# A change to a kernel

A Trainium2 kernel in raw Bass. Each change is traced through the code before it is run; then its result is given, and at the end why.

## The inputs

From the reference program:

~~~python
kernel_name = 'mk_conv_seq_d1_conv_nhwc64_566d78'
_drawn_inputs = setup_inputs
def setup_inputs(seed: int = 0):
    np.random.seed(seed)
    _w = jnp.asarray
    def _rec_inputs():
        import jax
        import jax.numpy as jnp
        _gk = jax.random.key(seed)
        x = 7.22e-05 + 1 * jax.random.normal(jax.random.fold_in(_gk, 1), (8, 128, 128, 64), jnp.float32)
        return x
    x = _rec_inputs()
    def _L0_conv_setup():
        import jax, jax.numpy as jnp
        import numpy as np
        KR = 3
        def _neighborhood(x):
            B, H, W, C = x.shape
            xp = jnp.pad(x, ((0, 0), (1, 1), (1, 1), (0, 0)))
            views = [xp[:, 1 + i:1 + i + H, 1 + j:1 + j + W, :] for i in (-1, 0, 1) for j in (-1, 0, 1)]
            return jnp.stack(views, axis=3)
        def _conv(x, w, b):
            return jax.lax.conv_general_dilated(x, w, window_strides=(1, 1), padding='SAME', dimension_numbers=('NHWC', 'HWIO', 'NHWC')) + b
        key = jax.random.key(seed)
        ks = jax.random.split(key, 10)
        B, H, W, D = (8, 128, 128, 64)
        g = lambda k, shape, fan: jax.random.normal(k, shape, jnp.float32) * np.float32(1.0 / np.sqrt(fan))
        return {'x': jax.random.normal(ks[0], (B, H, W, D), jnp.float32), 'Q_P': g(ks[1], (D, D), D), 'K_P': g(ks[2], (D, D), D), 'V_P': g(ks[3], (D, D), D), 'ff1_kernel': g(ks[4], (3, 3, D, D), 9 * D), 'ff1_bias': jax.random.normal(ks[5], (D,), jnp.float32) * 0.01, 'ff2_kernel': g(ks[6], (3, 3, D, 2 * D), 9 * D), 'ff2_bias': jax.random.normal(ks[7], (2 * D,), jnp.float32) * 0.01, 'ff3_kernel': g(ks[8], (3, 3, 2 * D, D), 9 * 2 * D), 'ff3_bias': jax.random.normal(ks[9], (D,), jnp.float32) * 0.01}
    _L0_conv_all = _L0_conv_setup()
    _L0_conv_in = {k: v for k, v in _L0_conv_all.items() if k in ('Q_P', 'K_P', 'V_P', 'ff1_kernel', 'ff1_bias', 'ff2_kernel', 'ff2_bias', 'ff3_kernel', 'ff3_bias', )}
    del _L0_conv_all
    return {
        "x": x,
        "L0_conv_Q_P": _L0_conv_in["Q_P"],
        "L0_conv_K_P": _L0_conv_in["K_P"],
        "L0_conv_V_P": _L0_conv_in["V_P"],
        "L0_conv_ff1_kernel": _L0_conv_in["ff1_kernel"],
        "L0_conv_ff1_bias": _L0_conv_in["ff1_bias"],
        "L0_conv_ff2_kernel": _L0_conv_in["ff2_kernel"],
        "L0_conv_ff2_bias": _L0_conv_in["ff2_bias"],
        "L0_conv_ff3_kernel": _L0_conv_in["ff3_kernel"],
        "L0_conv_ff3_bias": _L0_conv_in["ff3_bias"],
    }
def setup_inputs(seed=0):
    import zlib
    import numpy as np
    out = dict(_drawn_inputs(seed))
    spreads = {}
    factors = {'L0_conv_ff1_bias': 21.716, 'L0_conv_ff2_bias': 8.0, 'L0_conv_ff3_bias': 8.0}
    for name, (base, spread) in spreads.items():
        noise = np.random.default_rng([zlib.crc32(name.encode()), seed]).standard_normal(out[name].shape)
        drawn = base * np.exp(spread * noise) if base else spread * noise
        out[name] = jnp.asarray(drawn.astype(out[name].dtype))
    for name, factor in factors.items():
        out[name] = (out[name] * factor).astype(out[name].dtype)
    return out
~~~

## The kernel

This version passes the check below. Parts that the changes do not touch are left out, as marked.

~~~python
from contextlib import ExitStack
import concourse.bass as bass
from concourse import mybir
import numpy as np
F32 = mybir.dt.float32
F32R = mybir.dt.float32r
BF16 = mybir.dt.bfloat16
ALU = mybir.AluOpType
ACT = mybir.ActivationFunctionType
AX_X = mybir.AxisListType.X
IMAGES, H, W, C = 8, 128, 128, 64
PAIRS = IMAGES // 2
BAND = 8
BANDS = H // BAND
STEPS = BANDS + 1
ALL_STEPS = PAIRS * STEPS
PATCH = 8
HALO = PATCH + 2
KEYS = HALO * HALO
PATCHES = W // PATCH
GROUP = 4
GROUPS = PATCHES // GROUP
HALF = PATCHES // 2
# ... lines 24 to 31 stand in the diff
FULL = slice(0, 128)
LOWER, UPPER = slice(0, C), slice(C, 128)
STREAMS = (2, 1, 0, 3)
# ... lines 35 to 46 stand in the diff
    return (0, 1) if k == DRAIN else (0, RP)
def pairs3(k):
# ... lines 49 to 53 left out
def build(nc, x_bands, x_keys, qt2, kt, vbd, w1, w2, w3, b1, b2, b3, window, eye, eye16, out):
    with ExitStack() as ctx:
        def sb(name, shape, dt):
            return ctx.enter_context(nc.sbuf_tensor(name, shape, dt))
        def pb(name, shape):
            return ctx.enter_context(nc.psum_tensor(name, shape, F32))
        def sem(name):
            return ctx.enter_context(nc.semaphore(name))
# ... lines 62 to 67 left out
        w2l = sb("w2l", [128, 4, 4, 128], F32R)
# ... lines 69 to 80 left out
        rq = sb("rq", [128, PATCHES, C], F32)
        negmax = sb("negmax", [128, GROUPS, GROUP], F32)
        expsum = sb("expsum", [128, GROUPS, GROUP], F32)
# ... lines 84 to 90 stand in the diff
        m2_sb = sb("m2_sb", [128, 2, RP, 2, WT], F32)
        size = RP * 2 * W
# ... lines 93 to 103 left out
        raws = []
# ... lines 105 to 107 left out
            at += n
        half1 = work[:, at:at + 512].rearrange("c (i s n) -> c i s n", i=2, s=2)
# ... lines 110 to 118 stand in the diff
        w2_stage = sem("w2_stage")
        w3_stage = sem("w3_stage")
        w_ready = sem("w_ready")
        zeroed = sem("zeroed")
        pool_zeroed = sem("pool_zeroed")
        qk_done = sem("qk_done")
        qk_ready = sem("qk_ready")
        xc_in = sem("xc_in")
        xk_in = sem("xk_in")
        xr_in = sem("xr_in")
        r_done = [sem(f"r{i}_done") for i in range(2)]
        xs_in = sem("xs_in")
        v_done = sem("v_done")
        r_ready = sem("r_ready")
        scores_done = sem("scores_done")
        max_done = sem("max_done")
        exp_done = sem("exp_done")
        inv_done = sem("inv_done")
        prob_ready = sem("prob_ready")
        turned = sem("turned")
        probt_ready = sem("probt_ready")
        mixed = sem("mixed")
        y_ready = sem("y_ready")
        t_ready = sem("t_ready")
# ... lines 143 to 145 left out
        phase_begun = sem("phase_begun")
        act_read = sem("act_read")
        dve_read = sem("dve_read")
        sum_done = sem("sum_done")
        relu_done = sem("relu_done")
        dt_done = sem("dt_done")
        du_high = sem("du_high")
        du_low = sem("du_low")
        d_done = {CONV1: sem("du_done"), ODD: sem("dodd_done"), EVEN: sem("deven_done")}
        out_ready = sem("out_ready")
        sent = sem("sent")
        t_kept = sem("t_kept")
        u_kept = sem("u_kept")
        v_kept = sem("v_kept")
# ... lines 160 to 177 stand in the diff
            return G * ACT_READS + (which + 1 + ACT_READS - ACT_READS * behind - (1 if G is FINAL else 0))
        def middle_read(G, which, behind=0):
            n = {CONV1: 1, CONV3: 3, ODD: 5, EVEN: 6}[which]
            return G * DVE_READS + (n + DVE_READS - DVE_READS * behind - (2 if G is FINAL else 0))
        def outer_read(G, which, behind=0):
            n = {CONV1: 2, CONV3: 4, ODD: 7, EVEN: 8}[which]
            return G * DVE_READS + (n + DVE_READS - DVE_READS * behind - (2 if G is FINAL else 0))
        def relus(G, which, behind=0):
            return G * RELUS + ({CONV1: 1, ODD: 2, EVEN: 3}[which] - RELUS * behind)
# ... lines 187 to 193 stand in the diff
            wait(stage, 1)
            engine.tensor_tensor(mid[:, 0], half, g1, ALU.add)
# ... lines 196 to 219 left out
        def _(sp):
# ... lines 221 to 225 left out
            def load_xc(b):
                sp.dma_start(xc[:], x_bands[b]).then_inc(xc_in, 16)
            def load_xs(b):
                for rows, image in ((LOWER, UPPER), (UPPER, LOWER)):
                    sp.dma_start(xs[rows], x_bands[b][image, 1:1 + BAND, 1 + W // 2:1 + W]).then_inc(xs_in, 16)
            def load_xk(b):
                sp.dma_start(xk[:], x_keys[b]).then_inc(xk_in, 16)
            def load_xr(b):
                for i in range(2):
                    for odd, rows in ((i, LOWER), (1 - i, UPPER)):
                        sp.dma_start(xr[rows, :, i],
                                     x_bands[b][i * C:i * C + C, 1 + odd:1 + BAND:2, 1:1 + W]).then_inc(xr_in, 16)
            def keep(to, at, par, lo):
                for i, rows, image in ((0, FULL, FULL), (1, LOWER, UPPER), (1, UPPER, LOWER)):
                    sp.dma_start(kept[rows, to, at:at + 2, i],
                                 tf[image, par, lo:lo + 2, i, 1:1 + W]).then_inc(carried, 16)
            def keep_first(to, par):
                keep(to, 2, par, 0)
            def keep_last(to, par):
                keep(to, 0, par, 2)
            load_xc(0)
# ... lines 247 to 266 stand in the diff
                sp.wait_ge(out_ready, G + 1)
                first = (G + p) * RP
                if k == 1:
                    to = slots[:, bass.ds(first - RP, 12)].rearrange("c (n s) i w -> c n s i w", s=6)[:, :, 0:2]
                    sp.dma_start(to, sums[CONV3].rearrange("c (n s) i w -> c n s i w", n=2)).then_inc(sent, 16)
# ... lines 272 to 296 stand in the diff
                    sp.dma_start(t[:, 0:1].bitcast(F32), t[:, RP:RP + 1].bitcast(F32)).then_inc(u_kept, 16)
            schedule(sp, step)
            store(FINAL, PAIRS - 1, LAST)
            sp.wait_ge(sent, 16 * (FINAL + 2))
# ... lines 301 to 315 stand in the diff
                near, far = xc[:, 1:1 + BAND, 1:65], xs[:]
# ... lines 317 to 323 stand in the diff
            banks = [[both[:, n, 0:GROUP * KEYS].rearrange("q (a n) -> q a n", n=KEYS) for n in range(2)]
                     for both in score_banks]
            def masks(half):
                mask = window_sb[:].rearrange("q (o n) -> q o n", o=1).broadcast_to([128, GROUP, KEYS])
                for n, swap in ((0, False), (1, True)):
                    for rows in (LOWER, UPPER):
                        to = (UPPER if rows is LOWER else LOWER) if swap else rows
                        nc.tensor.matmul(banks[half][n][to], eye16_sb[rows, rows], mask[rows], start=True, stop=False)
            def scores(b, half):
                for a in range(GROUP):
                    for n, swap in ((0, False), (1, True)):
                        patch = half * HALF + n * GROUP + a
                        for rows in (LOWER, UPPER):
                            to = (UPPER if rows is LOWER else LOWER) if swap else rows
                            mm = nc.tensor.matmul(banks[half][n][to, a], rq[rows, patch],
                                                  xc[rows, :, patch * PATCH:patch * PATCH + HALO],
# ... lines 340 to 347 stand in the diff
                        last = nc.tensor.transpose(score_banks[half][0:KEYS, n, a * C:(a + 1) * C],
                                                   prob[rows, 2 * half + a // GROUP, a % GROUP], eye_sb[rows, rows])
                        if a == HALF - 1:
                            last.then_inc(turned, 1)
            def mix(b, half):
                if half == 0:
                    pe.wait_ge(xk_in, b * 16 + 16)
                pe.wait_ge(probt_ready, b * 2 + (half + 1))
                for a in range(HALF):
                    patch = half * HALF + a
                    for i, image in enumerate((LOWER, UPPER)):
# ... lines 359 to 366 stand in the diff
                    for i, image in ((1, UPPER), (0, LOWER)):
                        to = UPPER if odd != i else LOWER
                        bank = far_banks[to, i].rearrange("c (a r s) -> c a r s", r=RP, s=PATCH)
                        mm = nc.tensor.matmul(bank, v_sb[image, image], moving[image, :, odd::2], start=True, stop=True)
                        mm.then_inc(v_done, 1)
            def tap1(k, i, m, n, rows, o, s, start, stop):
# ... lines 373 to 375 left out
                bank = conv_banks[:, i if m in (1, 2) else 2 + i]
                mm = nc.tensor.matmul(bank[(LOWER, UPPER)[o], n * 256 + lo * 64:n * 256 + hi * 64],
                                      w1f[i][rows, m, s, o * C:o * C + C], dt[rows, lo + s:hi + s, m, i],
# ... lines 379 to 394 stand in the diff
                for n, m in enumerate((0, 3) if outer else (2, 1)):
                    for i, rows, o in ((0, LOWER, 0), (0, UPPER, 1), (1, UPPER, 0), (1, LOWER, 1)):
# ... lines 397 to 407 stand in the diff
                bank = conv_banks[:, bank_of(CONV3, j)]
                def tap(odd, s, start, stop):
                    rows, source = (LOWER, UPPER)[odd], (dodd, deven)[s % 2]
# ... lines 411 to 428 left out
            def tap2(k, which, j, rows, s, w, d, start, stop):
                lo, hi = pairs2(k)
                spans = [(lo, hi)]
                if k == 0 and (which, rows) == (EVEN, LOWER) and s == 0:
                    spans = [(0, 1), (2, RP)]
# ... lines 434 to 444 stand in the diff
                    pe.wait_ge(du_high, G * 2 + 1)
# ... lines 446 to 459 stand in the diff
                pe.wait_ge(du_low, G * 2 + (j // 2 + 1))
                for s in range(2):
# ... lines 462 to 474 left out
            pe.wait_ge(const_in, 16 * 9)
            nc.tensor.matmul(near_banks[:, 0, 0:C], qt_sb[:], kt_sb[:], start=True, stop=True).then_inc(qk_done, 1)
# ... lines 477 to 565 stand in the diff
        def _(act):
            def exps(b, g):
                act.wait_ge(max_done, b * GROUPS + (g + 1))
                for a in range(GROUP):
                    last = nc.scalar.activation(prob[:, g, a], score_banks[g // 2][:, g % 2, a * KEYS:(a + 1) * KEYS],
                                                ACT.Exp, bias=negmax[:, g, a:a + 1],
                                                accum_out=expsum[:, g, a:a + 1])
                last.then_inc(exp_done, 1)
            def keep_y(b, half):
                act.wait_ge(mixed, b * 2 + (half + 1))
                nc.scalar.copy(y[:, half * HALF:half * HALF + HALF],
                               near_banks[:, half].rearrange("c (a n) -> c a n", n=C)).then_inc(y_ready, 1)
# ... lines 578 to 584 stand in the diff
                               score_banks[half][0:KEYS].rearrange("n i (a q) -> n i a q", q=C)).then_inc(probt_ready, 1)
            def keep_u2(G, k):
                lo, hi = pairs1(k)
                act.wait_ge(conv1_done, G * 8 + 4)
                act.wait_ge(dve_read, middle_read(G, ODD, 1))
                nc.scalar.copy(m2_sb[:, 0, lo:hi].rearrange("c s i w -> c i s w"),
                               conv_banks[:, 0:2, lo * 64:hi * 64].rearrange("c i (s w) -> c i s w",
                                                                             w=WT)).then_inc(act_read, 1)
            def keep_m2(G, k, which):
                lo, hi = pairs(which, k)
                act.wait_ge(tile_done, filled(G, which, 0))
                if which == CONV3:
# ... lines 597 to 603 stand in the diff
                act.wait_ge(d_done[CONV1], parts(G, 1, 1))
                lo, hi = pairs1(k)
                to = relued[CONV1]
                rows = LOWER if k == DRAIN else FULL
# ... lines 608 to 621 left out
            def u_high(G, k, part):
                act.wait_ge(d_done[CONV1], parts(G, part))
                if part == 0:
                    act.wait_ge(u_kept, G * 32 + 32)
                streams, n = PARTS[part], new_slots(CONV1, k)
# ... lines 627 to 668 stand in the diff
            schedule(act, step)
            keep_m2(FINAL, LAST, CONV3)
        @block.vector
        def _(dve):
            def max_scores(b, g):
                dve.wait_ge(scores_done, b * 8 + (4 * (g // 2) + 4))
                nc.vector.tensor_reduce(negmax[:, g],
                                        score_banks[g // 2][:, g % 2, 0:GROUP * KEYS].rearrange("q (a n) -> q a n",
                                                                                                n=KEYS),
                                        AX_X, ALU.max, negate=True).then_inc(max_done, 1)
            def scale(b, g):
                dve.wait_ge(exp_done, b * GROUPS + (g + 1))
                nc.vector.reciprocal(expinv[:, g], expsum[:, g]).then_inc(inv_done, 1)
                dve.wait_ge(inv_done, b * GROUPS + (g + 1))
                inv = expinv[:, g].rearrange("q (a o) -> q a o", o=1).broadcast_to([128, GROUP, KEYS])
                nc.vector.tensor_tensor(prob[:, g], prob[:, g], inv, ALU.mult).then_inc(prob_ready, 1)
# ... lines 685 to 701 left out
            def transform(to, src, slots, part, done):
                if part == 0:
                    x1, x2 = (src[:, 0:slots, :, c:c + W - 1:2] for c in (1, 2))
                    nc.vector.tensor_tensor(to[:, 0:slots, 2], x2, x1, ALU.subtract)
                    nc.vector.tensor_tensor(to[:, 0:slots, 1], x1, x2, ALU.add).then_inc(done, 1)
                else:
                    x0, x2 = (src[:, 0:slots, :, c:c + W].rearrange("c s i (w m) -> c m s i w", m=2) for c in (0, 2))
                    outer = to[:, 0:slots, 0:4:3].rearrange("c s m i w -> c m s i w")
                    nc.vector.tensor_tensor(outer, x0, x2, ALU.subtract).then_inc(done, 1)
            def t_inputs(G, b, par, part):
                if part == 0:
# ... lines 713 to 718 stand in the diff
                streams, n = PARTS[part], new_slots(CONV1, k)
                nc.vector.tensor_tensor(dul[:, 1:n + 1, streams], du[:, 0:n, streams],
# ... lines 721 to 727 stand in the diff
                dve.wait_ge(tile_done, filled(G, which, 1))
                if which == CONV3:
                    dve.wait_ge(sent, G * 16 + 16)
                if which == CONV3:
                    nc.vector.scalar_tensor_tensor(left, m1, bias[:, 2:3], m2, ALU.add, ALU.add)
                    nc.vector.scalar_tensor_tensor(right, m1, bias[:, 2:3], m2, ALU.add,
                                                   ALU.subtract).then_inc(dve_read, 1)
# ... lines 735 to 759 left out
            def outer3(G, k):
                lo, hi = pairs3(k)
                dve.wait_ge(tile_done, filled(G, CONV3, 3))
                dve.wait_ge(dve_read, middle_read(G, CONV3))
                for n in range(2):
                    m = conv_banks[:, bank_of(CONV3, 2 + n)].rearrange("c (s i w) -> c s i w", i=2, w=WT)[:, lo:hi]
                    o = sums[CONV3][:, lo:hi, :, n::2]
                    last = nc.vector.tensor_tensor(o, m, o, ALU.add)
# ... lines 768 to 774 stand in the diff
                nc.vector.tensor_tensor(both, m03, both, ALU.add).then_inc(dve_read, 1)
            def inputs(G, k, which, part, behind=0):
                if part == 0:
                    dve.wait_ge(relu_done, relus(G, which, behind))
                    if which != CONV1:
                        dve.wait_ge(v_kept, G * 32 + (32 - 32 * behind))
                transform(d_new[which], relued[which], new_slots(which, k), part, d_done[which])
# ... lines 782 to 785 left out
                    nc.vector.memset(tf[:, i, :, :, c:c + 1], 0.0)
# ... lines 787 to 846 stand in the diff
                    for which in (ODD, EVEN):
# ... lines 848 to 854 left out
        def _(pool):
# ... lines 856 to 863 left out
            for i, (credit, n) in enumerate((
                    (act_read, ACT_READS), (dve_read, DVE_READS), (d_done[CONV1], 2), (d_done[ODD], 2),
                    (d_done[EVEN], 2), (sent, 32), (t_kept, 16), (u_kept, 32), (pool_zeroed, 1))):
                nc.gpsimd.memset(credits[:, i:i + 1], 0.0).then_inc(credit, n)
            pool.wait_ge(w_in, 80)
            whole_weights(nc.gpsimd, pool.wait_ge, raws[3], w3f, half3, w3_stage).then_inc(w_ready, 1)
def kernel(**inputs):
    import concourse.bacc as bacc
    from concourse.bass_utils import run_bass_kernel_spmd
# ... lines 873 to 887 left out
    w1 = np.zeros((128, 2, 3, 128), f32)
    w2 = np.zeros((128, 4, 3, 128), f32)
    w3 = np.zeros((128, 4, 3, 128), f32)
# ... lines 891 to 938 left out
~~~

## The check

Each version is built for the chip and then run in the instruction-level simulator with its race detector on. The run must end, and the outputs must be finite and agree with the reference within bounds. A version can fail by a data race, a semaphore race, a deadlock, NaN or inf, wrong values, a read of memory that it has not written, or a refusal by the build. The simulator fills memory that was never written with NaN and refuses most reads of bytes that still belong to an earlier tile.

## Change 1, to the kernel above

~~~diff
--- before.py
+++ after.py
@@ -24,8 +24,8 @@
 WP = W + 2
 WT = W // 2
 RP = BAND // 2
-LOADS = PAIRS * BANDS + 3
 RUN = PAIRS * BANDS
+LOADS = RUN + 1
 FINAL = RUN + 1
 DRAIN, LAST = BANDS, BANDS + 1
 NEG = -3.0e38
@@ -35,12 +35,12 @@
 PARTS = (slice(1, 3), slice(0, 4, 3))
 CONV1, CONV3, ODD, EVEN = range(4)
 FILLS = 12
-ORDER3 = (0, 2, 1, 3)
 ACT_READS, DVE_READS, RELUS = 4, 8, 3
 def fill_of(which, j):
     return j if which == CONV3 else 4 + 2 * j + (which == EVEN)
 def bank_of(which, j):
-    return ORDER3.index(j) if which == CONV3 else 2 * (which == EVEN) + j % 2
+    return j if which == CONV3 else 2 * j + (which == EVEN)
+V, MIX, ASK = 1, 2, 3
 def pairs1(k):
     return (0, 1) if k == DRAIN else (0, RP)
 def pairs2(k):
@@ -84,7 +84,7 @@
         expinv = sb("expinv", [128, GROUPS, GROUP], F32)
         prob = sb("prob", [128, GROUPS, GROUP, KEYS], F32)
         probt = sb("probt", [KEYS, 2, 2, HALF, C], F32)
-        y = rq
+        y = sb("y", [128, PATCHES, C], F32)
         tf = sb("tf", [128, 2, RP, 2, WP], F32)
         kept = sb("kept", [128, 2, RP, 2, W], F32)
         relued = {w: sb(f"relued{w}", [128, RP, 2, WP], F32) for w in (CONV1, ODD, EVEN)}
@@ -110,9 +110,12 @@
         half2, half3 = (work[:, at + n:at + n + 512].rearrange("c (s n) -> c s n", s=4) for n in (512, 1024))
         w2_mid = dodd[:].rearrange("c s m i w -> c (s m i w)")[:, 0:1024].rearrange("c (m s n) -> c m s n", m=2, s=4)
         conv_banks = pb("conv_banks", [128, 4, 512])
-        near_banks = pb("near_banks", [128, 2, 512])
-        far_banks = pb("far_banks", [128, 2, 512])
+        side_banks = pb("side_banks", [128, 4, 512])
+        near_banks, far_banks = side_banks[:, 0:2], side_banks[:, 2:4]
+        r_banks = conv_banks[:, 2:4]
         score_banks = (near_banks, far_banks)
+        def conv2_bank(which, j):
+            return (conv_banks if j < 2 else side_banks)[:, bank_of(which, j % 2)]
         const_in = sem("const_in")
         w_in = sem("w_in")
         w1_stage = [sem(f"w1{i}_stage") for i in range(2)]
@@ -160,18 +163,21 @@
         carried = sem("carried")
         block = ctx.enter_context(nc.Block())
         def schedule(eng, step):
-            def pair(p):
+            def pair(p, last=False):
                 g0 = p * BANDS
-                step(g0 + 1, p, 1, g0 + 2, 0, True)
-                with eng.Fori(0, (BANDS - 2) // 2) as h:
+                step(g0 + 1, p, 1, g0 + 2, 0, ASK)
+                with eng.Fori(0, (BANDS - 2) // 2 - (2 if last else 0)) as h:
                     for j in range(2):
-                        step(g0 + h * 2 + (2 + j), p, 2 + j, g0 + h * 2 + (3 + j), 1 - j, True)
-            step(0, None, 0, 1, 1, True)
+                        step(g0 + h * 2 + (2 + j), p, 2 + j, g0 + h * 2 + (3 + j), 1 - j, ASK)
+            step(0, None, 0, 1, 1, ASK)
             with eng.Fori(0, PAIRS - 1) as p:
                 pair(p)
-                step(p * BANDS + BANDS, p, 0, p * BANDS + (BANDS + 1), 1, True)
-            pair(PAIRS - 1)
-            step(RUN, PAIRS - 1, DRAIN, RUN, 0, False)
+                step(p * BANDS + BANDS, p, 0, p * BANDS + (BANDS + 1), 1, ASK)
+            pair(PAIRS - 1, True)
+            for n, att in enumerate((ASK, MIX, V, 0)):
+                G = RUN - 4 + n
+                step(G, PAIRS - 1, 2 + n % 2, G + 1, 1 - n % 2, att)
+            step(RUN, PAIRS - 1, DRAIN, RUN, 0, 0)
         def filled(G, which, j):
             return G * FILLS + (fill_of(which, j) + 1)
         def act_reads(G, which, behind=0):
@@ -187,7 +193,7 @@
         def parts(G, part, behind=0):
             return G * 2 + (part + 1 + 2 - 2 * behind)
         def carries(k, b):
-            return b * 96 + (48 if k == DRAIN else -48)
+            return b * 96 - {DRAIN: 0, LAST: 96}.get(k, 48)
         def split_weights(engine, wait, raw, wh, wl, mid, half, stage):
             g0, g1, g2 = (raw[:, :, t] for t in range(3))
             engine.tensor_tensor(half, g0, g2, ALU.add).then_inc(stage, 1)
@@ -247,20 +253,18 @@
             load_xs(0)
             load_xk(0)
             load_xr(0)
-            sp.dma_start(raws[0], w1).then_inc(w_in, 16)
-            for rows, other in ((LOWER, UPPER), (UPPER, LOWER)):
-                sp.dma_start(raws[1][rows], w1[other]).then_inc(w_in, 16)
-            for dst, src in zip(raws[2:], (w2, w3)):
-                sp.dma_start(dst, src).then_inc(w_in, 16)
-            sp.wait_ge(r_done[1], 2)
-            load_xs(1)
-            sp.wait_ge(scores_done, 8)
-            load_xc(1)
-            sp.wait_ge(mixed, 2)
-            load_xk(1)
+            for b in range(2):
+                sp.wait_ge(scores_done, b * 8 + 8)
+                load_xs(b + 1)
+                load_xc(b + 1)
+                sp.wait_ge(mixed, b * 2 + 2)
+                load_xk(b + 1)
             sp.wait_ge(t_ready, 2)
             load_xr(1)
             keep_first(1, 0)
+            sp.wait_ge(scores_done, 24)
+            load_xs(3)
+            load_xc(3)
             slots = out.rearrange("c g s i w -> c (g s) i w")
             def store(G, p, k):
                 lo, hi = pairs3(k)
@@ -272,25 +276,26 @@
                 else:
                     sp.dma_start(slots[:, bass.ds(first, hi - lo)], sums[CONV3][:, lo:hi]).then_inc(sent, 16)
             def step(G, p, k, b, par, att):
+                if att >= V:
+                    sp.wait_ge(t_ready, b * 2 + 2)
+                    load_xr(b + 1)
+                if att >= ASK:
+                    sp.wait_ge(scores_done, b * 8 + 24)
+                    load_xs(b + 3)
+                    load_xc(b + 3)
                 sp.wait_ge(conv1_done, G * 8 + 8)
                 sp.dma_start(dt[:, 0:1], dt[:, RP:RP + 1]).then_inc(t_kept, 16)
-                if att:
-                    sp.wait_ge(scores_done, b * 8 + 8)
-                    load_xs(b + 1)
-                    load_xc(b + 1)
+                if att >= MIX:
+                    sp.wait_ge(mixed, b * 2 + 4)
+                    load_xk(b + 2)
                 sp.wait_ge(tile_done, filled(G, CONV3, 3))
                 sp.dma_start(dodd[:, 0:2], dodd[:, RP:RP + 2]).then_inc(v_kept, 16)
                 sp.dma_start(deven[:, 0:1], deven[:, RP:RP + 1]).then_inc(v_kept, 16)
                 if p is not None:
                     store(G, p, k)
-                if att:
-                    sp.wait_ge(mixed, b * 2 + 2)
-                    load_xk(b + 1)
-                    sp.wait_ge(t_ready, b * 2 + 2)
-                    load_xr(b + 1)
                 if k != DRAIN:
                     keep_last(k % 2, k % 2)
-                if att:
+                if att >= V:
                     keep_first(k % 2, par)
                 sp.wait_ge(tile_done, filled(G, EVEN, 3))
                 for t in (duh, dul):
@@ -301,15 +306,14 @@
             sp.wait_ge(t_kept, 16 * (FINAL + 1))
             sp.wait_ge(u_kept, 32 * (FINAL + 1))
             sp.wait_ge(v_kept, 32 * FINAL)
-            sp.wait_ge(carried, 48 * (1 + 2 * RUN))
-            sp.wait_ge(xk_in, 16 * (LOADS - 1))
-            sp.wait_ge(xs_in, 32 * (LOADS - 1))
-            sp.wait_ge(xr_in, 64 * (LOADS - 1))
-            sp.wait_ge(xc_in, 16 * (LOADS - 1))
+            sp.wait_ge(carried, 48 * 2 * RUN)
+            sp.wait_ge(xk_in, 16 * LOADS)
+            sp.wait_ge(xs_in, 32 * LOADS)
+            sp.wait_ge(xr_in, 64 * LOADS)
+            sp.wait_ge(xc_in, 16 * LOADS)
         @block.tensor
         def _(pe):
-            def await_band(b):
-                pe.wait_ge(t_ready, b * 2)
+            def await_r(b):
                 pe.wait_ge(xc_in, b * 16 + 16)
                 pe.wait_ge(xs_in, b * 32 + 32)
             def r_product(b):
@@ -317,7 +321,7 @@
                 for n, band, done, swap in ((0, near, r_done[0], False), (1, far, r_done[1], True)):
                     for rows in (LOWER, UPPER):
                         to = (UPPER if rows is LOWER else LOWER) if swap else rows
-                        bank = far_banks[to, n].rearrange("c (a r s) -> c a r s", r=PATCH, s=PATCH)
+                        bank = r_banks[to, n].rearrange("c (a r s) -> c a r s", r=PATCH, s=PATCH)
                         nc.tensor.matmul(bank, qk[rows],
                                          band[rows].rearrange("c r (a s) -> c a r s", s=PATCH),
                                          start=True, stop=True).then_inc(done, 1)
@@ -340,8 +344,6 @@
                                                   start=False, stop=a == GROUP - 1)
                             if a == GROUP - 1:
                                 mm.then_inc(scores_done, 1)
-            def await_prob(b, half):
-                pe.wait_ge(prob_ready, b * GROUPS + (2 * half + 2))
             def turn(b, half):
                 for a in range(HALF):
                     for n, rows in enumerate((LOWER, UPPER)):
@@ -359,8 +361,6 @@
                         last = nc.tensor.matmul(near_banks[image, half, a * C:(a + 1) * C], xk[:, patch, image],
                                                 probt[:, half, i if a < GROUP else 1 - i, a], start=True, stop=True)
                 last.then_inc(mixed, 1)
-            def await_y(b):
-                pe.wait_ge(y_ready, b * 2 + 2)
             def v_product(b):
                 moving = y[:].rearrange("c a (r s) -> c a r s", s=PATCH)
                 for odd in range(2):
@@ -379,16 +379,11 @@
                                       start=start, stop=stop)
                 if stop:
                     mm.then_inc(conv1_done, 1)
-            def await_conv1(G, b, outer):
-                pe.wait_ge(dt_done, b * 2 - (0 if outer else 1))
-                if outer:
-                    pe.wait_ge(dve_read, outer_read(G, EVEN, 1))
-                else:
-                    pe.wait_ge(t_kept, G * 16 + 16)
-                    pe.wait_ge(dve_read, outer_read(G, ODD, 1))
-            def wholes(k, outer, first):
+            def wholes(k, outer, first, ahead=None):
                 for n, m in enumerate((0, 3) if outer else (2, 1)):
                     for i in range(2):
+                        if ahead and n == i == 1:
+                            ahead()
                         for o in ((0,) if k == DRAIN else (0, 1)):
                             tap1(k, i, m, n, FULL, o, o, first and n == 0, n == 1 and (k == DRAIN or not first))
             def quarters(k, outer, first):
@@ -397,11 +392,9 @@
                         if o == 1 or k != DRAIN:
                             tap1(k, i, m, n, rows, o, 1 - o, n == 0 and (first or k == DRAIN), n == 1 and not first)
             def conv3_tile(G, k, j, ahead=None):
-                if G is FINAL:
-                    pe.wait_ge(dve_read, outer_read(RUN, EVEN if j % 2 else ODD))
-                elif j == 0:
-                    pe.wait_ge(dve_read, middle_read(G, CONV1))
-                elif j == 1:
+                if j == 0:
+                    pe.wait_ge(dve_read, middle_read(RUN, EVEN) if G is FINAL else middle_read(G, CONV1))
+                elif j == 2 and G is not FINAL:
                     pe.wait_ge(dve_read, outer_read(G, CONV1))
                 lo, hi = pairs3(k)
                 m, part = STREAMS[j], j // 2
@@ -434,11 +427,11 @@
                 if k == 0 and (which, rows) == (ODD, UPPER) and s == 1:
                     spans = [(1, RP)]
                 for lo, hi in spans:
-                    mm = nc.tensor.matmul(conv_banks[:, bank_of(which, j), lo * 128:hi * 128],
+                    mm = nc.tensor.matmul(conv2_bank(which, j)[:, lo * 128:hi * 128],
                                           w[rows, STREAMS[j], 2 * (which == EVEN) + s],
                                           d[rows, lo + s:hi + s, STREAMS[j]], start=start, stop=stop)
                 return mm
-            def begin2(G, k, j, ahead=None):
+            def begin2(G, k, j, b, att):
                 if j == 0:
                     pe.wait_ge(act_read, act_reads(G, CONV3))
                     pe.wait_ge(dve_read, middle_read(G, CONV3))
@@ -446,14 +439,18 @@
                 elif j == 1:
                     pe.wait_ge(dve_read, outer_read(G, CONV3))
                 elif j == 2:
-                    pe.wait_ge(act_read, act_reads(G, EVEN))
+                    if att == ASK:
+                        pe.wait_ge(probt_ready, b * 2 + 5)
+                    elif att == MIX:
+                        pe.wait_ge(y_ready, b * 2 + 4)
                     pe.wait_ge(du_high, G * 2 + 2)
                 elif j == 3:
-                    pe.wait_ge(dve_read, middle_read(G, EVEN))
+                    if att == ASK:
+                        pe.wait_ge(probt_ready, b * 2 + 6)
+                    elif att:
+                        pe.wait_ge(t_ready, b * 2 + 2)
                 for s in range(2):
                     for w in (w2h, w2l):
-                        if ahead and s == 1 and w is w2l:
-                            ahead()
                         tap2(k, EVEN, j, LOWER, 1 - s, w, duh, s == 0 and w is w2h, False)
                         tap2(k, ODD, j, UPPER, s, w, duh, s == 0 and w is w2h, False)
             def go_on2(G, k, j):
@@ -477,89 +474,124 @@
             pe.wait_ge(qk_ready, 1)
             pe.wait_ge(xc_in, 16)
             pe.wait_ge(xs_in, 32)
-            r_product(0)
-            masks(0)
-            pe.wait_ge(r_ready, 1)
-            scores(0, 0)
-            pe.wait_ge(r_ready, 2)
-            masks(1)
-            scores(0, 1)
-            for half in range(2):
-                await_prob(0, half)
-                turn(0, half)
-            for half in range(2):
-                mix(0, half)
-            await_y(0)
-            v_product(0)
+            for b in range(3):
+                if b:
+                    await_r(b)
+                    pe.wait_ge(r_ready, b * 2)
+                    pe.sem_inc(phase_begun)
+                r_product(b)
+                if b:
+                    pe.wait_ge(probt_ready, b * 2)
+                    pe.sem_inc(phase_begun)
+                masks(0)
+                pe.wait_ge(r_ready, b * 2 + 1)
+                scores(b, 0)
+                masks(1)
+                pe.wait_ge(r_ready, b * 2 + 2)
+                scores(b, 1)
+                for half in range(2):
+                    pe.wait_ge(prob_ready, b * GROUPS + (2 * half + 2))
+                    turn(b, half)
+                if b < 2:
+                    pe.wait_ge(probt_ready, b * 2 + 2)
+                    mix(b, 0)
+                    mix(b, 1)
+                    pe.wait_ge(y_ready, b * 2 + 2)
+                if b == 0:
+                    v_product(0)
+                    pe.wait_ge(t_ready, 2)
             pe.wait_ge(w_ready, 3)
             pe.wait_ge(pool_zeroed, 1)
-            await_band(1)
+            pe.wait_ge(probt_ready, 6)
+            pe.wait_ge(dt_done, 2)
+            await_r(3)
+            def await_next(G, b, att):
+                if G is not RUN:
+                    pe.wait_ge(dve_read, middle_read(G, EVEN))
+                    if att:
+                        pe.wait_ge(dt_done, b * 2 + 2)
+                    else:
+                        pe.wait_ge(t_kept, G * 16 + 32)
+                    if att == ASK:
+                        await_r(b + 3)
+            def await_v(G, b, att):
+                if att:
+                    pe.wait_ge(dve_read, outer_read(G, EVEN, 1))
+                    pe.wait_ge(y_ready, b * 2 + 2)
+                if att == ASK:
+                    pe.wait_ge(r_ready, b * 2 + 6)
+            def await_turn(b):
+                pe.wait_ge(y_ready, b * 2 + 4)
+                pe.wait_ge(prob_ready, b * GROUPS + 3 * GROUPS)
+            def values_and_scores(b, att):
+                if att:
+                    v_product(b)
+                if att == ASK:
+                    masks(0)
+                    scores(b + 2, 0)
+                    pe.wait_ge(t_ready, b * 2 + 2)
+                    pe.sem_inc(phase_begun)
+                    masks(1)
+                    scores(b + 2, 1)
             def step(G, k, b, att):
-                if att:
-                    r_product(b)
-                    masks(0)
-                await_conv1(G, b, False)
+                if att == ASK:
+                    r_product(b + 2)
                 if k in (0, DRAIN):
-                    wholes(k, False, True)
+                    wholes(k, False, True, lambda: await_v(G, b, att))
                     quarters(k, False, False)
-                    if att:
-                        pe.wait_ge(r_ready, b * 2 + 2)
-                        pe.sem_inc(phase_begun)
-                        scores(b, 0)
-                        masks(1)
-                        scores(b, 1)
-                    await_conv1(G, b, True)
+                    values_and_scores(b, att)
                     wholes(k, True, True)
                     quarters(k, True, False)
                 else:
-                    pe.sem_inc(phase_begun)
                     quarters(k, False, True)
-                    pe.wait_ge(r_ready, b * 2 + 1)
-                    pe.sem_inc(phase_begun)
-                    scores(b, 0)
-                    wholes(k, False, False)
-                    await_conv1(G, b, True)
-                    pe.wait_ge(r_ready, b * 2 + 2)
-                    pe.sem_inc(phase_begun)
+                    wholes(k, False, False, lambda: await_v(G, b, att))
+                    if att:
+                        v_product(b)
                     quarters(k, True, True)
-                    masks(1)
-                    scores(b, 1)
+                    if att == ASK:
+                        masks(0)
+                        scores(b + 2, 0)
+                        pe.wait_ge(t_ready, b * 2 + 2)
+                        pe.sem_inc(phase_begun)
+                        masks(1)
+                        scores(b + 2, 1)
                     wholes(k, True, False)
-                for j in range(4):
-                    conv3_tile(G, k, j, (lambda: await_prob(b, 0)) if att and j == 3 else None)
-                if att:
-                    turn(b, 0)
-                begin2(G, k, 0)
+                conv3_tile(G, k, 0)
+                conv3_tile(G, k, 1)
+                if att >= MIX:
+                    if att == ASK:
+                        pe.wait_ge(exp_done, b * GROUPS + (2 * GROUPS + 2))
+                    mix(b + 1, 0)
+                    mix(b + 1, 1)
+                conv3_tile(G, k, 2)
+                conv3_tile(G, k, 3, (lambda: await_turn(b)) if att == ASK else None)
+                if att == ASK:
+                    turn(b + 2, 0)
+                    turn(b + 2, 1)
+                begin2(G, k, 0, b, att)
                 go_on2(G, k, 0)
-                begin2(G, k, 1, (lambda: await_prob(b, 1)) if att else None)
-                if att:
-                    turn(b, 1)
+                begin2(G, k, 1, b, att)
                 go_on2(G, k, 1)
                 end2(G, k, 0)
                 end2(G, k, 1)
-                if att:
-                    mix(b, 0)
-                    mix(b, 1)
-                begin2(G, k, 2)
+                begin2(G, k, 2, b, att)
                 go_on2(G, k, 2)
-                if att:
-                    await_y(b)
-                    pe.sem_inc(phase_begun)
-                    v_product(b)
-                begin2(G, k, 3)
+                begin2(G, k, 3, b, att)
                 go_on2(G, k, 3)
                 end2(G, k, 2)
-                end2(G, k, 3, (lambda: await_band(b + 1)) if k != DRAIN else None)
-            def pair(g0):
-                step(g0 + 1, 1, g0 + 2, True)
-                with pe.Fori(0, BANDS - 2) as h:
-                    step(g0 + h + 2, 2, g0 + h + 3, True)
-            step(0, 0, 1, True)
-            with pe.Fori(0, PAIRS - 1) as p:
+                end2(G, k, 3, lambda: await_next(G, b, att))
+            def pair(g0, last=False):
+                step(g0 + 1, 1, g0 + 2, ASK)
+                with pe.Fori(0, BANDS - 2 - (3 if last else 0)) as h:
+                    step(g0 + h + 2, 2, g0 + h + 3, ASK)
+            step(0, 0, 1, ASK)
+            for p in range(PAIRS - 1):
                 pair(p * BANDS)
-                step(p * BANDS + BANDS, 0, p * BANDS + (BANDS + 1), True)
-            pair(RUN - BANDS)
-            step(RUN, DRAIN, RUN, False)
+                step(p * BANDS + BANDS, 0, p * BANDS + (BANDS + 1), ASK)
+            pair(RUN - BANDS, True)
+            for n, att in enumerate((MIX, V, 0)):
+                step(RUN - 3 + n, 2, RUN - 2 + n, att)
+            step(RUN, DRAIN, RUN, 0)
             for j in range(4):
                 conv3_tile(FINAL, LAST, j)
         @block.scalar
@@ -578,7 +610,7 @@
             def keep_r(b, half):
                 act.wait_ge(r_done[half], b * 2 + 2)
                 nc.scalar.copy(rq[:, half * HALF:half * HALF + HALF],
-                               far_banks[:, half].rearrange("c (a n) -> c a n", n=C)).then_inc(r_ready, 1)
+                               r_banks[:, half].rearrange("c (a n) -> c a n", n=C)).then_inc(r_ready, 1)
             def keep_turned(b, half):
                 act.wait_ge(turned, b * 4 + (2 * half + 2))
                 nc.scalar.copy(probt[:, half],
@@ -597,7 +629,8 @@
                     act.wait_ge(dve_read, middle_read(RUN, EVEN) if G is FINAL else middle_read(G, EVEN, 1))
                 else:
                     act.wait_ge(dve_read, middle_read(G, CONV1 if which == ODD else CONV3))
-                bank = conv_banks[:, bank_of(which, 0)].rearrange("c (s i w) -> c s i w", i=2, w=WT)
+                bank = (conv_banks[:, 0] if which == CONV3 else conv2_bank(which, 0)).rearrange("c (s i w) -> c s i w",
+                                                                                                i=2, w=WT)
                 nc.scalar.copy(m2_sb[:, which % 2, lo:hi], bank[:, lo:hi]).then_inc(act_read, 1)
             def relu_conv1(G, k):
                 act.wait_ge(dve_read, outer_read(G, CONV1))
@@ -627,42 +660,47 @@
                 nc.scalar.copy(duh[:, 1:n + 1, streams], du[:, 0:n, streams]).then_inc(du_high, 1)
             act.wait_ge(const_in, 16 * 9)
             act.wait_ge(zeroed, 1)
-            for half in range(2):
-                keep_r(0, half)
-            for g in range(GROUPS):
-                exps(0, g)
-            for half in range(2):
-                keep_turned(0, half)
-            for half in range(2):
-                keep_y(0, half)
+            for b in range(3):
+                for half in range(2):
+                    keep_r(b, half)
+                for g in range(GROUPS):
+                    exps(b, g)
+                for half in range(2):
+                    keep_turned(b, half)
+                if b < 2:
+                    for half in range(2):
+                        keep_y(b, half)
             act.wait_ge(pool_zeroed, 1)
             def step(G, p, k, b, par, att):
-                if att:
-                    keep_r(b, 0)
+                if att == ASK:
+                    keep_r(b + 2, 0)
                 if p is not None:
                     relu_conv2(G, None, ODD, 1)
-                if att:
-                    keep_r(b, 1)
+                if att == ASK:
+                    keep_r(b + 2, 1)
                 if p is not None:
                     relu_conv2(G, None, EVEN, 1)
                 keep_u2(G, k)
-                if att:
-                    for g in range(3):
-                        exps(b, g)
+                if att == ASK:
+                    exps(b + 2, 0)
                 relu_conv1(G, k)
-                if att:
-                    exps(b, 3)
+                if att == ASK:
+                    exps(b + 2, 1)
                 keep_m2(G, k, CONV3)
+                if att == ASK:
+                    exps(b + 2, 2)
                 u_high(G, k, 0)
+                if att == ASK:
+                    exps(b + 2, 3)
                 u_high(G, k, 1)
-                if att:
-                    keep_turned(b, 0)
-                    keep_turned(b, 1)
+                if att >= MIX:
+                    keep_y(b + 1, 0)
+                    keep_y(b + 1, 1)
+                if att == ASK:
+                    keep_turned(b + 2, 0)
+                    keep_turned(b + 2, 1)
                 keep_m2(G, k, ODD)
                 keep_m2(G, k, EVEN)
-                if att:
-                    keep_y(b, 0)
-                    keep_y(b, 1)
                 if k == DRAIN:
                     relu_conv2(G, k, ODD)
                     relu_conv2(G, k, EVEN)
@@ -713,6 +751,8 @@
                     dve.wait_ge(t_ready, b * 2 + 2)
                     if G is not None:
                         dve.wait_ge(t_kept, G * 16 + 32)
+                    else:
+                        dve.wait_ge(pool_zeroed, 1)
                 transform(dt[:, 1:RP + 1], tf[:, par], RP, part, dt_done)
             def u_low(G, k, part):
                 dve.wait_ge(du_high, G * 2 + (part + 1))
@@ -721,7 +761,8 @@
                                         duh[:, 1:n + 1, streams].bitcast(F32), ALU.subtract).then_inc(du_low, 1)
             def middle(G, k, which):
                 lo, hi = pairs(which, k)
-                bank = conv_banks[:, bank_of(which, 1)].rearrange("c (s i w) -> c s i w", i=2, w=WT)
+                bank = (conv_banks[:, 1] if which == CONV3 else conv2_bank(which, 1)).rearrange("c (s i w) -> c s i w",
+                                                                                                i=2, w=WT)
                 m1, m2 = bank[:, lo:hi], m2_sb[:, which % 2, lo:hi]
                 left, right = (sums[which][:, lo:hi, :, n::2] for n in range(2))
                 dve.wait_ge(act_read, act_reads(G, which))
@@ -768,7 +809,7 @@
                 last.then_inc(dve_read, 1)
             def outer(G, k, which, behind=0):
                 lo, hi = pairs(which, k)
-                m03 = conv_banks[:, bank_of(which, 2):bank_of(which, 3) + 1, lo * 128:hi * 128]
+                m03 = side_banks[:, which == EVEN::2, lo * 128:hi * 128]
                 both = sums[which][:, lo:hi].rearrange("c s i (w n) -> c n (s i w)", n=2)
                 dve.wait_ge(tile_done, filled(G, which, 3) if not behind else G * FILLS + (fill_of(which, 3) + 1 - FILLS))
                 dve.wait_ge(dve_read, middle_read(G, which, behind))
@@ -787,60 +828,65 @@
             nc.vector.memset(expsum[:], 0.0).then_inc(zeroed, 1)
             dve.wait_ge(qk_done, 1)
             nc.vector.tensor_copy(qk[:], near_banks[:, 0, 0:C]).then_inc(qk_ready, 1)
-            for g in range(GROUPS):
-                max_scores(0, g)
-            for g in range(GROUPS):
-                scale(0, g)
+            def attend(b):
+                for g in range(GROUPS):
+                    max_scores(b, g)
+                for g in range(GROUPS):
+                    scale(b, g)
+            attend(0)
             dve.wait_ge(w_in, 80)
             for i in range(2):
                 last = whole_weights(nc.vector, dve.wait_ge, raws[i], w1f[i], half1[:, i], w1_stage[i])
             last.then_inc(w_ready, 1)
+            add_x(None, 0, 0, 1)
+            add_x(None, 0, 0, 0)
+            attend(1)
             dve.wait_ge(pool_zeroed, 1)
             split_weights(nc.vector, dve.wait_ge, raws[2], w2h, w2l, w2_mid, half2, w2_stage).then_inc(w_ready, 1)
-            add_x(None, 0, 0, 1)
-            add_x(None, 0, 0, 0)
+            attend(2)
             dve.wait_ge(w_ready, 3)
-            t_inputs(None, 0, 0, 0)
+            for part in range(2):
+                t_inputs(None, 0, 0, part)
             def step(G, p, k, b, par, att):
                 if p is not None:
                     outer(G, None, ODD, 1)
-                if k != DRAIN:
-                    dve.wait_ge(t_kept, G * 16 + 16)
-                    t_inputs(None, b - 1, k % 2, 1)
-                if p is not None:
                     outer(G, None, EVEN, 1)
                     inputs(G, None, ODD, 0, 1)
+                    inputs(G, None, ODD, 1, 1)
                 if att:
-                    max_scores(b, 0)
+                    add_x(k, b, par, 1)
+                    add_x(k, b, par, 0)
                 if p is not None:
                     inputs(G, None, EVEN, 0, 1)
                 middle1(G, k)
-                if att:
-                    for g in range(1, GROUPS):
-                        max_scores(b, g)
+                if att == ASK:
+                    max_scores(b + 2, 0)
+                    max_scores(b + 2, 1)
                 outer1(G, k)
+                if att == ASK:
+                    max_scores(b + 2, 2)
+                    max_scores(b + 2, 3)
                 if p is not None:
                     inputs(G, None, EVEN, 1, 1)
-                    inputs(G, None, ODD, 1, 1)
                 inputs(G, k, CONV1, 0)
                 inputs(G, k, CONV1, 1)
+                if att == ASK:
+                    scale(b + 2, 0)
+                middle(G, k, CONV3)
+                if att == ASK:
+                    scale(b + 2, 1)
+                u_low(G, k, 0)
+                if att == ASK:
+                    scale(b + 2, 2)
+                    scale(b + 2, 3)
+                u_low(G, k, 1)
+                outer3(G, k)
+                finish(G, k, b)
                 if att:
-                    scale(b, 0)
-                    scale(b, 1)
-                middle(G, k, CONV3)
-                u_low(G, k, 0)
-                outer3(G, k)
-                if att:
-                    scale(b, 2)
-                    scale(b, 3)
-                u_low(G, k, 1)
-                finish(G, k, b)
+                    t_inputs(G, b, par, 0)
+                    t_inputs(G, b, par, 1)
                 middle(G, k, ODD)
                 middle(G, k, EVEN)
-                if att:
-                    add_x(k, b, par, 1)
-                    add_x(k, b, par, 0)
-                    t_inputs(G, b, par, 0)
                 if k == DRAIN:
                     for which in (ODD, EVEN):
                         outer(G, k, which)
~~~

### Trace

1. Hunks in order.
- Constants: `LOADS = RUN + 1` = 33; `bank_of` is remapped; attention levels V, MIX and ASK appear.
- `y` becomes its own SBUF tensor instead of `rq`.
- PSUM: `side_banks` holds near and far; `r_banks` is `conv_banks[:, 2:4]`; `conv2_bank` is added.
- `schedule`: the last pair is cut, then four Python steps ASK, MIX, V, 0. `carries` is rewritten.
- SP prologue: the five weight DMAs on `w_in` are removed; loads for b+1 go into a two-trip loop; `load_xs(3)` and `load_xc(3)` are added.
- SP step and tail: loads reordered, final counts changed.
- PE: `await_r`, new conv1, conv3 and conv2 waits, a three-band prologue, scores two bands ahead.
- ACT: `keep_r` reads `r_banks`; prologue and step follow b+2.
- DVE: `attend(b)`, `add_x` before the second and third attention, `side_banks` in `outer`, reordered step.

2. Load counts. xc: 0, 1, 2, 3 in the prologue, then b+3 for b = 1 to 29 (G = 0 to 28), reaching 32: 33 loads, `xc_in` 528 = 16 * 33. xk: 0, 1, 2, then b+2 for b = 1 to 30: 33. xr: 0, 1, then b+1 for b = 1 to 31: 33. `carried`: one `keep_first` in the prologue, 32 `keep_last` and 31 in steps make 64 groups of 48, which is `48 * 2 * RUN`. The tail constants agree.

3. Conv2 banks. For j = 2, 3 `conv2_bank` gives side bank `2 * (j % 2) + (which == EVEN)`: ODD 0 and 2, EVEN 1 and 3. `outer` takes `side_banks[:, which == EVEN::2]`, a slice starting at 0 or 1 with step 2. The same banks are named.

4. Band 0 in the prologue. `qk` is copied from near bank 0 and PE waits `qk_ready`. `r_product(0)` writes conv banks 2 and 3; `masks(0)` writes near. `scores(0, 0)` waits `r_ready` 1, `masks(1)` writes far, and `scores(0, 1)` waits `r_ready` 2. ACT `exps` and DVE `scale` lead to `prob_ready` 2 and 4, so `turn(0, half)` overwrites a score bank only after its exponentials have been read. `mix(0, half)` overwrites near only after `pe.wait_ge(probt_ready, b * 2 + 2)`, value 2. `v_product(0)` writes far after `probt_ready` 2 and `y_ready` 2. Nothing unordered is met here.

5. SP over the same span: `sp.wait_ge(scores_done, 8)` precedes `load_xs(1)` and `load_xc(1)`. `scores_done` reaches 8 only when all eight final score matmuls are complete, and MATMULs complete in program order on TensorE, so `r_product(0)`, which read xc and xs, is done too. `mixed` 2 precedes `load_xk(1)`. On trip b = 1, SP waits `scores_done` 16.

6. Who now writes the raw weights? The removed lines are `sp.dma_start(raws[0], w1).then_inc(w_in, 16)`, the two-trip loop for `raws[1]`, and the two-trip loop for `raws[2:]`. Their increments are 16 + 32 + 32 = 80. The readers remain: `dve.wait_ge(w_in, 80)` and `pool.wait_ge(w_in, 80)`. Searching the added lines for `w_in`, `raws[`, or a DMA from `w1`, `w2` or `w3` gives none. The new SP loop begins directly after `load_xr(0)`.

7. Could an unprinted line supply them? Left-out lines are untouched by the change, so whatever they do was also done before. The old removed DMAs alone made exactly 80, the value both waits name. The unprinted SP lines 221 to 225 plausibly carry the constants: `const_in` is awaited at `16 * 9`, and qt, kt, vbd, window, eye, eye16, b1, b2, b3 are nine. No moved copy of the weight loads appears in any hunk, so on the printed lines `w_in` stays at 0.

8. Following DVE: memsets, `qk` copy, `attend(0)`, then `dve.wait_ge(w_in, 80)`. It stops there for ever. `add_x(None, 0, 0, 1)` and its partner stand behind it, so `t_ready` never reaches 2.

9. Following PE: after `v_product(0)` comes `pe.wait_ge(t_ready, 2)`. It is never met, so `r_product(1)` is not issued. ACT is on b = 1 in `keep_r(1, 0)`, waiting `r_done[0]` at 4; it holds 2. SP is at `scores_done` 16, holding 8. Pool finishes its credits and stops at `pool.wait_ge(w_in, 80)`. All five streams wait and no DMA in flight can raise `w_in`. The DMAs still in flight (`load_xs(1)`, `load_xc(1)`, `load_xk(1)`) raise only their own semaphores.

10. Would something fail before that stop? `y` adds 16 * 64 * 4 = 4096 bytes per partition; the total cannot be formed from the printed sizes. It would be a refusal only if the old layout had less than that free. The `r_banks` read by ACT in `keep_r(0, half)` is ordered by `r_done[half]` at 2. `keep_y` writes the new `y` after `mixed`, and `v_product(0)` reads it after `y_ready` 2. None of these gives a race. The credit memsets raise `act_read`, `dve_read` and the rest independently of the stopped engines, before any step increments them.

11. Later places, which the stop keeps from being reached: conv1's far-bank use guarded by `await_v`, and `conv3_tile` j = 2 writing conv bank 2, which waits `outer_read(G, CONV1)`. They cannot outrank a stop in the prologue.

12. Weighing: the missing producer for `w_in` is certain on every schedule and is met in the first band. A space refusal from `y` or an unseen supply of weights is the remaining doubt. The forecast is a hang, with DVE and Pool on `w_in` and PE on `t_ready`.

Verdict before the run: it deadlocks (chance of passing: 4 in 100).

### Result

The version deadlocked.

~~~text
DeadlockException: Deadlock detected!
simulate(): machine quiescent with 36 timeline(s) still parked — deadlock:
  core 0 I-5665: parked on SemWait { wait: SyncWait { sync_type: semaphore, id: 114, ant_name: Some("r0_done"), wait_mode: sem_ge_imm, wait_value: Some(4), wait_reg: None }, receive_overhead_ns: 8 }
  core 0 I-6801: parked on SemWait { wait: SyncWait { sync_type: semaphore, id: 101, ant_name: Some("w_in"), wait_mode: sem_ge_imm, wait_value: Some(80), wait_reg: None }, receive_overhead_ns: 7 }
[cut]
~~~

## Trying a fix

Step 6 found it: `w_in` has lost its 80. I-6801 is parked on `w_in` at 80, and I-5665 on `r0_done` at 4, which is the stop of step 9. The other parked timelines are cut. The repair restores the five DMAs into `raws` before SP's first wait.

~~~diff
--- before.py
+++ after.py
@@ -254,4 +254,9 @@
             load_xk(0)
             load_xr(0)
+            sp.dma_start(raws[0], w1).then_inc(w_in, 16)
+            for rows, other in ((LOWER, UPPER), (UPPER, LOWER)):
+                sp.dma_start(raws[1][rows], w1[other]).then_inc(w_in, 16)
+            for dst, src in zip(raws[2:], (w2, w3)):
+                sp.dma_start(dst, src).then_inc(w_in, 16)
             for b in range(2):
                 sp.wait_ge(scores_done, b * 8 + 8)
~~~

One, two and two DMAs of 16 give 80 again, issued before any wait, so DVE and Pool pass `w_in` and `t_ready` can reach 2. The risk is a second fault behind the stop: `add_x` now precedes the splitting of `raws[2]`, whose place inside `work` is left out, and the reordered steps have not yet run. The printed bank waits and load counts agree, so a pass is likelier than not. Chance of passing: 82 in 100.

The patched version failed with a data race.

~~~text
RaceCondition: Single-core race (core 0)
READ(kept) without proper synchronization with prior op WRITE(kept) that updates carried to 64, but this READ only waited on carried >= 48. The prior op is SDMA packets on HWDGE queue of SP (qSPDynamicHW) engines 0,1,2,3,4,5,6,7,8,9,10,11,12,13,14,15 (#51 on engine 0).
Prior Instruction I-114 :  SP DMACopy out=[dt.float32@kept_set:[[2048, 128], [256, 2], [1, 128]]] in=[dt.float32@tf_set+521:[[2080, 128], [260, 2], [1, 128]]] queue=qSPDynamicHW mode=Copy oob_is_err=True cce_op=AluOpType.bypass single_packet=False ant_dge_precooked=False  update:S[carried]+=16
[cut]
~~~

### A second try, on top of the first

The first fault is gone, and a second one that the deadlock hid now shows. I-114 takes `carried` to 64 from offset 521 = 2 * 260 + 1, so it is the first DMA of `keep_last(0, 0)` in step 0. A read of `kept` waited for 48 only, which `carries(0, 1)` gives; the reading line is cut, likely in the left-out `finish`. Formerly `t_ready` at 4 stood before `keep_last`, and `add_x` behind `finish`. The change moved `add_x` ahead of `finish`, and `store` with its `out_ready` wait is skipped where `p` is None. The repair must hold step 0's keeps behind `out_ready` at 1. By the same move, `add_x` may overwrite the `tf` half that the previous `keep_last` reads, so it gets the `carried` wait that `finish` likely gave it.

~~~diff
--- before.py
+++ after.py
@@ -299,4 +299,6 @@
                 if p is not None:
                     store(G, p, k)
+                else:
+                    sp.wait_ge(out_ready, G + 1)
                 if k != DRAIN:
                     keep_last(k % 2, k % 2)
@@ -860,4 +862,5 @@
                     inputs(G, None, ODD, 1, 1)
                 if att:
+                    dve.wait_ge(carried, carries(k, b))
                     add_x(k, b, par, 1)
                     add_x(k, b, par, 0)
~~~

Step 0 now keeps only after `out_ready` is 1, as every later step does through `store`. Before `add_x` the wait counts 1 + 2 * G groups of 48, all issued by the end of SP's step G - 1, so no cycle is seen. It may be redundant. The risks are that the left-out `finish` does not raise `out_ready` in step 0, and that another reordered access races further on. Chance of passing: 72 in 100.

The patched version passed the check.

The pass agrees with the reading that step 0's keeps must come after the read of `kept`, for which `out_ready` serves; the version was not run on a chip. Both faults are cured. `finish` reading `kept` and raising `out_ready` rests on left-out lines. The added `carried` wait, which answers no message, guesses at `add_x` and was not tested alone: it may repeat a wait there or be more order than needed. Given up is the overlap of `keep_last(0, 0)` with `finish` in step 0.

## Why change 1 failed

Two rules decide the case. A wait needs increments that reach its value; for `w_in` this comes from the code and the message. The Trainium skill's "Debugging Trainium Hangs" lists unsatisfiable semaphore waits as a cause of hangs, so a chip would hang too (not run). Before the change, the five loads issued after `load_xr(0)` protected both readers of `raws`.

The second rule is that a DMA may overwrite bytes only when it is ordered after their reader. A wait for at least a count orders the read after the writes that it counted; it does not hold a later write back until the read is over. An increment that the wait did not count leaves the count sound when it is ordered after the wait or after the counted increments, but that alone does not protect the bytes. In step 0 no printed line ordered the keep after the read. Before the change a chain did: DVE ran `finish`, then `add_x`, which leads to `t_ready`, and SP kept only after that. The wait on `t_ready` still stands in SP's step, but with `add_x` ahead of `finish` it no longer says that `finish` is over.

The trace in hindsight. The forecast was right, by the right cause. Step 6 decided it, and the stop of step 9 is the one that the message shows.

Steps 1 and 2 are false in their numbers. `BANDS` is 128 / 8 = 16 and `PAIRS` is 4, so `RUN` is 64 and `LOADS` is 65, not 33. The xc loads in steps run over b = 1 to 61, the xk loads over b = 1 to 62 and the xr loads over b = 1 to 63, each reaching 64, and `xc_in` ends at 1040. `carried` gets 1 + 64 + 63 = 128 groups of 48, which is still `48 * 2 * RUN`, so the conclusion that the tail constants agree stands.

Step 11 is false in "conv1's far-bank use guarded by `await_v`": `tap1` writes only `conv_banks`; the far-bank writer that `await_v` guards is `v_product`.

Step 7 rested partly on left-out SP lines; the parked `w_in` wait settles that they do not supply 80. Step 10 left space open; the program was built and run, so `y` fits.

The trace missed the race in step 0. Step 1 lists the reordered steps of SP and DVE, but no step asks which order `t_ready` had carried. The deadlock hid that race until the weight loads were back. The patched version ran the steps to the end and passed.

To carry over. When a change removes or moves instructions that raise a semaphore, list each removed `then_inc` and match it against every surviving wait on that semaphore, confirming that the remaining increments still reach the value. When it moves the work behind a semaphore, list what else the wait on it had ordered, above all in a first step that skips other waits.
